# PSUM bank reassignment and reordered hand-over from the first feed-forward phase to the second WKV phase

A Trainium2 kernel in raw Bass, reviewed for correctness before it was run.

## The reference

~~~python
import numpy as np
import jax
import jax.numpy as jnp
def _softmax(x, axis=-1):
    return jax.nn.softmax(x, axis=axis)
def _gelu(x):
    return jax.nn.gelu(x, approximate=True)
def _silu(x):
    return jax.nn.silu(x)
def _sigmoid(x):
    return jax.nn.sigmoid(x)
def _layernorm(x, axis=-1, eps=1e-05):
    m = jnp.mean(x, axis=axis, keepdims=True)
    v = jnp.var(x, axis=axis, keepdims=True)
    return (x - m) / jnp.sqrt(v + eps)
def _scatter_add(tgt, idx, src, axis=0):
    return tgt.at[idx].add(src)
def _segment_sum(src, seg, n):
    return jax.ops.segment_sum(src, seg, n)
kernel_name = 'mk_flamingo_gated_d2_seqx_r8_4bec26'
def setup_inputs(seed: int=0):
    np.random.seed(seed)
    _w = jnp.asarray
    def _rec_inputs():
        import jax
        import jax.numpy as jnp
        _rk = jax.random.key(seed)
        x = 0.000341 + 1 * jax.random.normal(jax.random.fold_in(_rk, 1), (8, 128, 256), jnp.float32)
        _lenS = 128 - jax.random.randint(jax.random.fold_in(_rk, 7), (8,), 0, max(1, 128 // 4) + 1, jnp.int32)
        _lenS2 = 128 - jax.random.randint(jax.random.fold_in(_rk, 8), (8,), 0, max(1, 128 // 4) + 1, jnp.int32)
        _ctx_2048P = jax.random.normal(jax.random.fold_in(_rk, 11), (8, 16, 256), jnp.float32)
        _ctx_2048c = jax.random.dirichlet(jax.random.fold_in(_rk, 511), 0.3 * jnp.ones((16,), jnp.float32), (8, 128))
        _ctx_2048t = jnp.einsum('bsk,bkd->bsd', _ctx_2048c, _ctx_2048P)
        _ctx_2048t = _ctx_2048t * jax.lax.rsqrt(jnp.mean(jnp.square(_ctx_2048t)) + 1e-12) * 0.953939
        ctx_2048 = -1.47943e-05 + 1.00017 * (_ctx_2048t + 0.3 * jax.random.normal(jax.random.fold_in(_rk, 611), (8, 128, 256), jnp.float32))
        _g = jax.random.normal(jax.random.fold_in(_rk, 9001), (2, 2), jnp.float32)
        _g = jnp.sign(_g) * jnp.maximum(jnp.abs(_g), 1.0) + (_g == 0) * 1.0
        g_xattn = _g[0]
        g_ffn = _g[1]
        return (x, ctx_2048, g_xattn, g_ffn)
    x, ctx_2048, g_xattn, g_ffn = _rec_inputs()
    def _L0_xattn_setup():
        import jax, jax.numpy as jnp
        import numpy as np
        def _wkv(time_decay, time_first, k, v):
            w = -jnp.exp(time_decay)
            u = time_first
            B, T, C = k.shape
            aa = jnp.zeros((B, C), dtype=k.dtype)
            bb = jnp.zeros((B, C), dtype=k.dtype)
            pp = jnp.full((B, C), -1e+38, dtype=k.dtype)
            def step(carry, kv_t):
                aa, bb, pp = carry
                kt, vt = kv_t
                ww = u + kt
                q = jnp.maximum(pp, ww)
                e1 = jnp.exp(pp - q)
                e2 = jnp.exp(ww - q)
                y_t = (e1 * aa + e2 * vt) / (e1 * bb + e2)
                ww2 = pp + w
                q2 = jnp.maximum(ww2, kt)
                e1b = jnp.exp(ww2 - q2)
                e2b = jnp.exp(kt - q2)
                new_carry = (e1b * aa + e2b * vt, e1b * bb + e2b, q2)
                return (new_carry, y_t)
            ks = jnp.transpose(k, (1, 0, 2))
            vs = jnp.transpose(v, (1, 0, 2))
            _, ys = jax.lax.scan(step, (aa, bb, pp), (ks, vs))
            return jnp.transpose(ys, (1, 0, 2))
        key = jax.random.key(seed)
        k1, k2, k3, k4 = jax.random.split(key, 4)
        B, T, C = (8, 128, 256)
        return {'batch_size': B, 'seq_len': T, 'embedding_dim': C, 'time_decay': jax.random.normal(k1, (C,), dtype=jnp.float32), 'time_first': jax.random.normal(k2, (C,), dtype=jnp.float32), 'k': jax.random.normal(k3, (B, T, C), dtype=jnp.float32), 'v': jax.random.normal(k4, (B, T, C), dtype=jnp.float32)}
    _L0_xattn_all = _L0_xattn_setup()
    _L0_xattn_in = {k: v for k, v in _L0_xattn_all.items() if k in ('time_decay', 'time_first')}
    del _L0_xattn_all
    def _L0_ffn_setup():
        import jax, jax.numpy as jnp
        import numpy as np
        EPS = 1e-06
        def rmsnorm(x):
            return x * jax.lax.rsqrt(jnp.mean(x * x, axis=-1, keepdims=True) + EPS)
        def activation_quant(x):
            scale = 127.0 / jnp.clip(jnp.max(jnp.abs(x), axis=-1, keepdims=True), 1e-05, None)
            return jnp.clip(jnp.round(x * scale), -128, 127) / scale
        def weight_quant(w):
            scale = 1.0 / jnp.clip(jnp.mean(jnp.abs(w)), 1e-05, None)
            return jnp.clip(jnp.round(w * scale), -1, 1) / scale
        def ste(x, q):
            return x + jax.lax.stop_gradient(q - x)
        def bitlinear(x, w):
            xn = rmsnorm(x)
            xq = ste(xn, activation_quant(xn))
            wq = ste(w, weight_quant(w))
            return jnp.einsum('bsd,hd->bsh', xq, wq)
        key = jax.random.key(seed)
        k1, k2, k3, k4 = jax.random.split(key, 4)
        d_model, hidden = (256, 1024)
        x = jax.random.normal(k1, (4, 256, d_model), dtype=jnp.float32)
        w_gate = jax.random.normal(k2, (hidden, d_model), dtype=jnp.float32) * 0.02
        w_up = jax.random.normal(k3, (hidden, d_model), dtype=jnp.float32) * 0.02
        w_down = jax.random.normal(k4, (d_model, hidden), dtype=jnp.float32) * 0.02
        return {'x': x, 'w_gate': w_gate, 'w_up': w_up, 'w_down': w_down}
    _L0_ffn_all = _L0_ffn_setup()
    _L0_ffn_in = {k: v for k, v in _L0_ffn_all.items() if k in ('w_gate', 'w_up', 'w_down')}
    del _L0_ffn_all
    def _L1_xattn_setup():
        import jax, jax.numpy as jnp
        import numpy as np
        B_DIM, T_DIM, C_DIM = (16, 128, 256)
        def _wkv(w, u, k, v):
            Bn, Tn, Cn = k.shape
            NEG_INF = jnp.float32(-1e+38)
            def step(carry, kv_t):
                p, q, o = carry
                kt, vt = kv_t
                no = jnp.maximum(o, u + kt)
                A = jnp.exp(o - no)
                E = jnp.exp(u + kt - no)
                y = (A * p + E * vt) / (A * q + E)
                no2 = jnp.maximum(w + o, kt)
                A2 = jnp.exp(w + o - no2)
                E2 = jnp.exp(kt - no2)
                return ((A2 * p + E2 * vt, A2 * q + E2, no2), y)
            init = (jnp.zeros((Bn, Cn), k.dtype), jnp.zeros((Bn, Cn), k.dtype), jnp.full((Bn, Cn), NEG_INF, k.dtype))
            kT = jnp.moveaxis(k, 1, 0)
            vT = jnp.moveaxis(v, 1, 0)
            _, yT = jax.lax.scan(step, init, (kT, vT))
            return jnp.moveaxis(yT, 0, 1)
        key = jax.random.key(seed)
        k1, k2, k3, k4 = jax.random.split(key, 4)
        w = -jnp.exp(jax.random.normal(k1, (C_DIM,), jnp.float32))
        u = jax.random.normal(k2, (C_DIM,), jnp.float32)
        k = jax.random.normal(k3, (B_DIM, T_DIM, C_DIM), jnp.float32)
        v = jax.random.normal(k4, (B_DIM, T_DIM, C_DIM), jnp.float32)
        return {'B': B_DIM, 'T': T_DIM, 'C': C_DIM, 'w': w, 'u': u, 'k': k, 'v': v}
    _L1_xattn_all = _L1_xattn_setup()
    _L1_xattn_in = {k: v for k, v in _L1_xattn_all.items() if k in ('w', 'u')}
    del _L1_xattn_all
    def _L1_ffn_setup():
        import jax, jax.numpy as jnp
        import numpy as np
        QMAX = 127.0
        EPS = 1e-08
        def _quant_dequant(v, axis):
            scale = jnp.max(jnp.abs(v), axis=axis, keepdims=True) / QMAX
            scale = jnp.maximum(scale, EPS)
            q = jnp.clip(jnp.round(v / scale), -QMAX, QMAX)
            return q * scale
        def _ste(v, axis):
            return v + jax.lax.stop_gradient(_quant_dequant(v, axis) - v)
        key = jax.random.key(seed)
        k1, k2, k3 = jax.random.split(key, 3)
        H, I = (256, 704)
        x = jax.random.normal(k1, (4, 256, H), dtype=jnp.float32)
        w_gate_up = jax.random.normal(k2, (2 * I, H), dtype=jnp.float32) * H ** (-0.5)
        w_down = jax.random.normal(k3, (H, I), dtype=jnp.float32) * I ** (-0.5)
        return {'x': x, 'w_gate_up': w_gate_up, 'w_down': w_down}
    _L1_ffn_all = _L1_ffn_setup()
    _L1_ffn_in = {k: v for k, v in _L1_ffn_all.items() if k in ('w_gate_up', 'w_down')}
    del _L1_ffn_all
    return {'x': x, 'ctx_2048': ctx_2048, 'g_xattn': g_xattn, 'g_ffn': g_ffn, 'L0_xattn_time_decay': _L0_xattn_in['time_decay'], 'L0_xattn_time_first': _L0_xattn_in['time_first'], 'L0_ffn_w_gate': _L0_ffn_in['w_gate'], 'L0_ffn_w_up': _L0_ffn_in['w_up'], 'L0_ffn_w_down': _L0_ffn_in['w_down'], 'L1_xattn_w': _L1_xattn_in['w'], 'L1_xattn_u': _L1_xattn_in['u'], 'L1_ffn_w_gate_up': _L1_ffn_in['w_gate_up'], 'L1_ffn_w_down': _L1_ffn_in['w_down']}
def reference(x, ctx_2048, g_xattn, g_ffn, L0_xattn_time_decay, L0_xattn_time_first, L0_ffn_w_gate, L0_ffn_w_up, L0_ffn_w_down, L1_xattn_w, L1_xattn_u, L1_ffn_w_gate_up, L1_ffn_w_down):
    import jax
    import jax.numpy as jnp
    def _L0_xattn_ref(batch_size, seq_len, embedding_dim, time_decay, time_first, k, v):
        import jax, jax.numpy as jnp
        import numpy as np
        def _wkv(time_decay, time_first, k, v):
            w = -jnp.exp(time_decay)
            u = time_first
            B, T, C = k.shape
            aa = jnp.zeros((B, C), dtype=k.dtype)
            bb = jnp.zeros((B, C), dtype=k.dtype)
            pp = jnp.full((B, C), -1e+38, dtype=k.dtype)
            def step(carry, kv_t):
                aa, bb, pp = carry
                kt, vt = kv_t
                ww = u + kt
                q = jnp.maximum(pp, ww)
                e1 = jnp.exp(pp - q)
                e2 = jnp.exp(ww - q)
                y_t = (e1 * aa + e2 * vt) / (e1 * bb + e2)
                ww2 = pp + w
                q2 = jnp.maximum(ww2, kt)
                e1b = jnp.exp(ww2 - q2)
                e2b = jnp.exp(kt - q2)
                new_carry = (e1b * aa + e2b * vt, e1b * bb + e2b, q2)
                return (new_carry, y_t)
            ks = jnp.transpose(k, (1, 0, 2))
            vs = jnp.transpose(v, (1, 0, 2))
            _, ys = jax.lax.scan(step, (aa, bb, pp), (ks, vs))
            return jnp.transpose(ys, (1, 0, 2))
        assert seq_len <= 128
        return _wkv(time_decay, time_first, k, v)
    def _L0_ffn_ref(x, w_gate, w_up, w_down):
        import jax, jax.numpy as jnp
        import numpy as np
        EPS = 1e-06
        def rmsnorm(x):
            return x * jax.lax.rsqrt(jnp.mean(x * x, axis=-1, keepdims=True) + EPS)
        def activation_quant(x):
            scale = 127.0 / jnp.clip(jnp.max(jnp.abs(x), axis=-1, keepdims=True), 1e-05, None)
            return jnp.clip(jnp.round(x * scale), -128, 127) / scale
        def weight_quant(w):
            scale = 1.0 / jnp.clip(jnp.mean(jnp.abs(w)), 1e-05, None)
            return jnp.clip(jnp.round(w * scale), -1, 1) / scale
        def ste(x, q):
            return x + jax.lax.stop_gradient(q - x)
        def bitlinear(x, w):
            xn = rmsnorm(x)
            xq = ste(xn, activation_quant(xn))
            wq = ste(w, weight_quant(w))
            return jnp.einsum('bsd,hd->bsh', xq, wq)
        gate = jax.nn.silu(bitlinear(x, w_gate))
        up = bitlinear(x, w_up)
        return bitlinear(gate * up, w_down)
    def _L1_xattn_ref(B, T, C, w, u, k, v):
        import jax, jax.numpy as jnp
        import numpy as np
        B_DIM, T_DIM, C_DIM = (16, 128, 256)
        def _wkv(w, u, k, v):
            Bn, Tn, Cn = k.shape
            NEG_INF = jnp.float32(-1e+38)
            def step(carry, kv_t):
                p, q, o = carry
                kt, vt = kv_t
                no = jnp.maximum(o, u + kt)
                A = jnp.exp(o - no)
                E = jnp.exp(u + kt - no)
                y = (A * p + E * vt) / (A * q + E)
                no2 = jnp.maximum(w + o, kt)
                A2 = jnp.exp(w + o - no2)
                E2 = jnp.exp(kt - no2)
                return ((A2 * p + E2 * vt, A2 * q + E2, no2), y)
            init = (jnp.zeros((Bn, Cn), k.dtype), jnp.zeros((Bn, Cn), k.dtype), jnp.full((Bn, Cn), NEG_INF, k.dtype))
            kT = jnp.moveaxis(k, 1, 0)
            vT = jnp.moveaxis(v, 1, 0)
            _, yT = jax.lax.scan(step, init, (kT, vT))
            return jnp.moveaxis(yT, 0, 1)
        return _wkv(w, u, k, v)
    def _L1_ffn_ref(x, w_gate_up, w_down):
        import jax, jax.numpy as jnp
        import numpy as np
        QMAX = 127.0
        EPS = 1e-08
        def _quant_dequant(v, axis):
            scale = jnp.max(jnp.abs(v), axis=axis, keepdims=True) / QMAX
            scale = jnp.maximum(scale, EPS)
            q = jnp.clip(jnp.round(v / scale), -QMAX, QMAX)
            return q * scale
        def _ste(v, axis):
            return v + jax.lax.stop_gradient(_quant_dequant(v, axis) - v)
        I = w_down.shape[1]
        xq = _ste(x, axis=-1)
        w1q = _ste(w_gate_up, axis=-1)
        gate_up = jnp.einsum('bsh,oh->bso', xq, w1q)
        gate, up = (gate_up[..., :I], gate_up[..., I:])
        h = jax.nn.silu(gate) * up
        hq = _ste(h, axis=-1)
        w2q = _ste(w_down, axis=-1)
        return jnp.einsum('bsi,oi->bso', hq, w2q)
    x = x + jnp.tanh(g_xattn[0]) * _L0_xattn_ref(8, 128, 256, L0_xattn_time_decay, L0_xattn_time_first, _layernorm(x, axis=-1), ctx_2048)
    x = x + jnp.tanh(g_ffn[0]) * _L0_ffn_ref(_layernorm(x, axis=-1), L0_ffn_w_gate, L0_ffn_w_up, L0_ffn_w_down)
    x = x + jnp.tanh(g_xattn[1]) * _L1_xattn_ref(8, 128, 256, L1_xattn_w, L1_xattn_u, _layernorm(x, axis=-1), ctx_2048)
    x = x + jnp.tanh(g_ffn[1]) * _L1_ffn_ref(_layernorm(x, axis=-1), L1_ffn_w_gate_up, L1_ffn_w_down)
    return x
_drawn_inputs = setup_inputs
def setup_inputs(seed=0):
    import zlib
    import numpy as np
    out = dict(_drawn_inputs(seed))
    spreads = {'g_ffn': (-1.0, 0.2)}
    factors = {}
    for name, (base, spread) in spreads.items():
        noise = np.random.default_rng([zlib.crc32(name.encode()), seed]).standard_normal(out[name].shape)
        drawn = base * np.exp(spread * noise) if base else spread * noise
        out[name] = jnp.asarray(drawn.astype(out[name].dtype))
    for name, factor in factors.items():
        out[name] = (out[name] * factor).astype(out[name].dtype)
    return out
~~~

## The kernel before

This version passed the check below.

Parts that the change does not touch are left out, as marked.

~~~python
import numpy as np
import concourse.bass as bass
from concourse import mybir
from contextlib import ExitStack
def flamingo_gated_kernel(nc, x_in, ctx_t, chan, eye, w0, w1_gu, w1_dn, scales, out):
    f32, f16, bf16 = mybir.dt.float32, mybir.dt.float16, mybir.dt.bfloat16
    ALU, ACT, AX = mybir.AluOpType, mybir.ActivationFunctionType, mybir.AxisListType
    B, T, C = x_in.shape
    NCH = C // 128
    TP = T + 1
    W2 = NCH * TP
    HID0 = w0.shape[2] // NCH
    NJ0 = HID0 // 128
    PH = w1_gu.shape[0]
    NJ1 = w1_gu.shape[2]
    HID1 = PH * NJ1
    HALF0, HALF1 = HID0 // 2, HID1 // 2
    ROUND = float(3 * 2 ** 22)
    MAGIC = ROUND + 0x6600
    OFF = -1536.0
    QMAX = 127.0
    LN_EPS = 1e-5
    RMS_EPS = 1e-6
    MIN0 = 1e-5
    MIN1 = 1e-8
    L = B
    ctx = ExitStack()
    with ctx:
        def sb(name, shape, dt=f32):
            return ctx.enter_context(nc.sbuf_tensor(name, shape, dt))
        def pb(name, shape, dt=f32):
            return ctx.enter_context(nc.psum_tensor(name, shape, dt))
        def sem(name):
            return ctx.enter_context(nc.semaphore(name))
        X = sb("X", [128, B, C])
        V = sb("V", [128, B, NCH, TP])
        CH = sb("CH", [128, 12])
        I32 = sb("I32", [128, 128])
        I16 = sb("I16", [128, 128], f16)
        ones = sb("ones", [128, 2 * T])
        minus_half = sb("minus_half", [128, 1])
# ... lines 42 to 45 left out
        W0q = sb("W0q", [128, 3, NCH * HID0], bf16)
        W1 = sb("W1", [PH, 2, NJ1, C])
        W1m = sb("W1m", [PH, 2, 2, C])
        W1q = sb("W1q", [128, NCH * 2, PH, NJ1], bf16)
        D1 = sb("D1", [128, NCH, HID1])
        D1m = sb("D1m", [128, NCH, HID1])
        D1q = sb("D1q", [PH, NJ1, C], bf16)
        S1 = sb("S1", [PH, 2 * NJ1])
        R1 = sb("R1", [PH, 2 * NJ1])
        SD = sb("SD", [128, NCH])
        RD = sb("RD", [128, NCH])
# ... lines 57 to 60 left out
        UAB = sb("UAB", [128, 2, 2, NCH])
        AB = sb("AB", [128, 2, 2, 2, NCH])
        DIA = sb("DIA", [128, 2, 2, 2, NCH, 128])
        gate = sb("gate", [128, 4])
        DEC = sb("DEC", [128, 2, 2, NCH, TP])
# ... lines 66 to 72 left out
        MV = sb("MV", [128, 2, 2])
        VE = sb("VE", [128, 2, 1])
        RSTD = sb("RSTD", [128, 2, 1])
        K = sb("K", [128, 2, C])
        EG = sb("EG", [128, 2, 2, NCH * TP])
        SC = sb("SC", [128, 2, 2, NCH * TP])
        LN = sb("LN", [128, 2, C])
        R0 = sb("R0", [128, 2, C])
        NR = sb("NR", [128, 2, 2, C])
        Y = sb("Y", [128, 2, C])
        FST6 = sb("FST6", [128, 2, 6])
        FMV = sb("FMV", [128, 2, 2])
        XC = sb("XC", [128, 2, C])
        AX1 = sb("AX1", [128, 2, 1])
        RX1 = sb("RX1", [128, 2, 1])
        QS1 = sb("QS1", [128, 2, 1])
        P1 = sb("P1", [128, 2, 8])
        P2 = sb("P2", [128, 2, 8])
        QX = sb("QX", [128, 2, C])
        XQ = sb("XQ", [128, 2, C], bf16)
        GS = sb("GS", [128, 2, HALF1])
        US = sb("US", [128, 2, HALF1])
        SIL = sb("SIL", [128, 2, HALF0])
        H = sb("H", [128, 2, HID0])
        SQ = sb("SQ", [128, HID0])
        SS = sb("SS", [128, 2, 1])
        AX2 = sb("AX2", [128, 2, 1])
        RX2 = sb("RX2", [128, 2, 1])
        QS2 = sb("QS2", [128, 2, 1])
        HM = sb("HM", [128, 2, HID0])
        HQ = sb("HQ", [128, 2, NJ0, 128], bf16)
        OS = sb("OS", [128, 2, C])
        pP = [pb(f"pP{h}", [128, 2, 512]) for h in range(2)]
        pT = pb("pT", [128, 512])
        pO = pb("pO", [128, 512])
        pH32 = pb("pH32", [128, 2, C])
        pW = pb("pW", [128, 2, C])
        pH = pH32[:, :, :].rearrange("p k c -> p (k c)").bitcast(f16).rearrange("p (j n) -> p j n", j=NJ0)
        pT16 = pT[:, :].bitcast(f16)
        pK = [pT, pO]
        pND = [pH32, pW]
        pB = [pP[h][:, 0, :].bitcast(f16) for h in range(2)]
        pD = [pP[h][:, 1, :].bitcast(f16) for h in range(2)]
        s_chan, s_eye, s_x0, s_xr, s_v, s_vr, s_w1, s_d1, s_out = map(sem, (
            "chan_loaded", "eye_loaded", "x_first_loaded", "x_rest_loaded", "v_first_loaded", "v_rest_loaded",
            "w1_loaded", "d1_loaded", "out_stored"))
        s_w0 = [sem(f"w0_loaded_{name}") for name in ("gate", "up", "down")]
        s_pads, s_cst, s_ones, s_u, s_wexp, s_d, s_dec, s_gate, s_ab, s_gab, s_dia, s_i16, s_magic = map(sem, (
            "pads_set", "pool_constants", "ones_set", "u_split", "w_exp", "decay_exp", "decay_tiles", "gates_tanh",
            "ab_exp", "ab_gated", "ab_diagonals", "eye16_ready", "magic_set"))
        s_abs, s_wsum, s_wtot, s_wmean, s_wscale, s_wworth, s_wA, s_w0q = map(sem, (
            "w0_abs", "w0_partial", "w0_total", "w0_mean", "w0_scale", "w0_worth", "w0_rounded",
            "w0_ternary"))
        s_wB = sem("w0_down_rounded")
        s_amx, s_scl, s_rcp, s_sout, s_sin = map(sem, (
            "w1_rowmax", "w1_rowscale", "w1_recip", "scales_stored", "scales_loaded"))
        s_w1m, s_w1t, s_w1q, s_d1m, s_d1t, s_d1q = map(sem, (
            "w1_rounded", "w1_transposed", "w1_quantised", "d1_rounded", "d1_transposed", "d1_quantised"))
        s_bn, s_mv, s_ve, s_rstd, s_k, s_kT, s_exp, s_ev, s_scan, s_nd, s_ln, s_r0, s_nr, s_y = map(sem, (
            "bn_done", "meanvar_ready", "var_eps", "rstd_ready", "k_ready", "kT_ready", "exp_ready", "ev_ready",
            "scan_done", "numden_ready", "ln_den", "recip_guess", "newton_residue", "y_ready"))
        s_xw = [sem(f"x_updated_wkv{layer}") for layer in range(2)]
        s_xf = [sem(f"x_updated_ffn{layer}") for layer in range(2)]
        s_fbn, s_fmv, s_xc, s_ax1, s_rx1, s_qs1, s_qx, s_xT, s_xq, s_mm, s_gs, s_sil, s_us, s_h = map(sem, (
            "ffn_bn_done", "ffn_meanvar", "x_centred", "x_absmax", "x_recip_absmax", "x_quant_scale", "x_rounded",
            "x_transposed", "x_quantised", "gateup_ready", "gate_scaled", "silu_ready", "up_scaled", "h_ready"))
        s_ax2, s_rx2, s_qs2, s_sq, s_hma, s_hmb, s_hT, s_hq, s_dn, s_os = map(sem, (
            "h_absmax", "h_recip_absmax", "h_quant_scale", "h_sumsq", "h_rounded_act", "h_rounded_pool",
            "h_transposed", "h_quantised", "down_ready", "down_scaled"))
        s_var, s_rg, s_m1, s_unit, s_usq, s_ms, s_hr, s_rg2, s_m2, s_deq = map(sem, (
            "x_var_eps", "x_rstd_over_guard", "x_magnitude", "x_unit", "x_unit_squared", "h_mean_square", "h_rrms",
            "h_unit_over_guard", "h_magnitude", "down_unit"))
        s_pausev, s_pausep = sem("vector_pauses"), sem("pool_pauses")
        block = ctx.enter_context(nc.Block())
        EDGE = 3
        def phases(eng, steps):
            for k, step in enumerate(steps):
                for i in range(EDGE):
                    if k:
                        steps[k - 1](L + i, L + i)
                    step(i, i)
                step(EDGE, EDGE)
                with eng.Fori(EDGE + 1, L - 1, 2) as s:
                    step(s, 4)
                    step(s + 1, 5)
            for i in range(EDGE):
                steps[-1](L + i, L + i)
        def has(m, lag):
            return 0 <= m - lag < L
        @block.sync
        def _(sp):
            xv = x_in.rearrange("b t c -> t b c")
            sp.dma_start(CH[:, :], chan).then_inc(s_chan, 16)
            sp.dma_start(X[:, 0:2, :], xv[:, 0:2, :]).then_inc(s_x0, 16)
            sp.dma_start(I32[:, :], eye).then_inc(s_eye, 16)
            sp.dma_start(V[:, 0:2, :, :], ctx_t[:, 0:2, :, :]).then_inc(s_v, 16)
            sp.dma_start(X[:, 2:B, :], xv[:, 2:B, :]).then_inc(s_xr, 16)
            sp.dma_start(V[:, 2:B, :, :], ctx_t[:, 2:B, :, :]).then_inc(s_vr, 16)
            for w in range(3):
                sp.dma_start(W0[:, w, :], w0[:, w, :]).then_inc(s_w0[w], 16)
            sp.dma_start(W1[:, :, :, :], w1_gu).then_inc(s_w1, 16)
            sp.dma_start(D1[:, :, :], w1_dn).then_inc(s_d1, 16)
            ng = 2 * HID1
            sp.wait_ge(s_scl, 2)
            sp.dma_start(scales[0:ng].rearrange("(h p j) -> p h j", h=2, j=NJ1),
                         S1[:, :].rearrange("p (h j) -> p h j", h=2)).then_inc(s_sout, 16)
            sp.dma_start(scales[ng:ng + C].rearrange("(p c) -> p c", c=NCH), SD[:, :]).then_inc(s_sout, 16)
# ... lines 180 to 183 left out
            for b in range(B):
                sp.wait_ge(s_xf[1], b + 1)
                sp.dma_start(out[b, :, :], X[:, b, :]).then_inc(s_out, 16)
            sp.wait_ge(s_out, 16 * B)
        @block.gpsimd
        def _(pool):
# ... lines 190 to 195 left out
            def wkv(layer):
                def step(s, m):
# ... lines 198 to 205 left out
                    if has(m, 1):
                        p, t = (m - 1) % 2, s - 1 + layer * L
                        if layer == 0 and m == 1:
                            pool.wait_ge(s_v, 16)
                        if layer == 0 and m == 3:
                            pool.wait_ge(s_vr, 16)
                        v = V[:, s - 1, :, :].rearrange("p c t -> p (c t)")
# ... lines 213 to 219 left out
            def ffn(layer):
                G = MIN0 if layer == 0 else MIN1 * QMAX
# ... lines 222 to 235 left out
                def step(s, m):
                    if layer == 0 and m == 0:
                        pool.wait_ge(s_wworth, 1)
                    if has(m, 2) and layer == 0:
                        p, t = (m - 2) % 2, s - 2
                        q = P2[:, p, :]
# ... lines 242 to 252 left out
                    if has(m, 0):
# ... lines 254 to 261 left out
                        g.tensor_tensor(q[:, 1:2], q[:, 0:1], minus_half[:, :], ALU.pow).then_inc(s_rg, 1)
                    if has(m, 2) and layer == 0:
                        p, t = (m - 2) % 2, s - 2
                        pool.wait_ge(s_qs2, t + 1)
                        pool.sem_inc(s_pausep, 1)
                        g.tensor_scalar(HM[:, p, HALF0:HID0], H[:, p, HALF0:HID0], QS2[:, p, :], MAGIC, ALU.mult,
                                        ALU.add).then_inc(s_hmb, 1)
                    if has(m, 1) and layer == 1:
                        p, t = (m - 1) % 2, s - 1 + L
                        for h in range(2):
# ... lines 272 to 285 left out
                        pool.wait_ge(s_m1, t + 1)
                        if layer == 0:
                            g.tensor_tensor(q[:, 5:6], q[:, 2:3], wworth[:, 0:1], ALU.mult)
                            g.tensor_tensor(q[:, 6:7], q[:, 2:3], wworth[:, 1:2], ALU.mult).then_inc(s_unit, 1)
                            pool.wait_ge(s_unit, t + 1)
                            pool.sem_inc(s_pausep, 1)
                            g.tensor_scalar(q[:, 7:8], q[:, 6:7], q[:, 6:7], G * G / HID0, ALU.mult, ALU.mult).then_inc(s_usq, 1)
                        else:
                            g.tensor_tensor(q[:, 5:6], q[:, 2:3], wworth[:, 4:5], ALU.mult)
                            g.tensor_tensor(q[:, 6:7], q[:, 2:3], wworth[:, 5:6], ALU.mult).then_inc(s_unit, 1)
                return step
            def with_weights(step):
                def both(s, m):
                    step(s, m)
                    if m == 0:
                        pool.wait_ge(s_wscale, 1)
                        pool.sem_inc(s_pausep, 1)
                        g.tensor_scalar(W0[:, 2, :], W0[:, 2, :], wscale[:, 2:3], ROUND, ALU.mult,
                                        ALU.add).then_inc(s_wB, 1)
                return both
            def with_d1(step):
                def both(s, m):
                    step(s, m)
                    if m == 1:
                        pool.wait_ge(s_rcp, 2)
                        pool.wait_ge(s_d1, 16)
                        for c in range(NCH):
                            g.tensor_scalar(D1m[:, c, :], D1[:, c, :], RD[:, c:c + 1], MAGIC, ALU.mult,
                                            ALU.add).then_inc(s_d1m, 1)
                return both
            phases(pool, [wkv(0), with_weights(ffn(0)), with_d1(wkv(1)), ffn(1)])
        @block.scalar
        def _(act):
            a = nc.scalar
            act.wait_ge(s_chan, 16)
            a.activation(wexp[:, :], CH[:, 0:2], ACT.Exp).then_inc(s_wexp, 1)
            act.wait_ge(s_wexp, 1)
            a.activation(dec[:, 0, :], wexp[:, :], ACT.Exp, scale=-1.0)
            a.activation(dec[:, 1, :], CH[:, 4:6], ACT.Exp).then_inc(s_d, 1)
            a.activation(gate[:, 0:2], CH[:, 8:10], ACT.Tanh, scale=-1.0)
            a.activation(gate[:, 2:4], CH[:, 10:12], ACT.Tanh).then_inc(s_gate, 1)
            act.wait_ge(s_u, 1)
            a.activation(AB[:, :, 0, :, :], UAB[:, :, :, :], ACT.Exp).then_inc(s_ab, 1)
            def wkv(layer, weights):
                def step(s, m):
                    if m == 0:
                        a.preload_act_table_set("natural_log_exp_and_others")
                    if m == 1:
                        act.wait_ge(s_pads, 1)
                    if has(m, 1):
                        p, t = (m - 1) % 2, s - 1 + layer * L
                        act.wait_ge(s_kT, t + 1)
                        a.activation(EG[:, p, 1, :].rearrange("p (c t) -> p c t", c=NCH)[:, :, 1:TP],
                                     pK[p][:, 0:C].rearrange("p (c t) -> p c t", c=NCH), ACT.Exp).then_inc(s_exp, 1)
                    weights(s, m)
                    if has(m, 2):
                        p, t = (m - 2) % 2, s - 2 + layer * L
                        act.wait_ge(s_nd, t + 1)
                        a.activation(LN[:, p, :], pND[p][:, 1, :], ACT.Ln).then_inc(s_ln, 1)
                        act.wait_ge(s_ln, t + 1)
                        a.activation(R0[:, p, :], LN[:, p, :], ACT.Exp, scale=-1.0).then_inc(s_r0, 1)
                return step
            def abs_piece(s, m):
                if 3 <= m < 9:
                    if m == 3:
                        act.wait_ge(s_w0[0], 16)
                        act.wait_ge(s_w0[1], 16)
                    if m == 5:
                        act.wait_ge(s_w0[2], 16)
                    w = W0[:, :, :].rearrange("p m n -> p (m n)")
                    a.activation(absdump[:, :], w[:, bass.ds((s - 3) * HID0, HID0)], ACT.Abs,
                                 accum_out=wabs[:, bass.ds(s - 3, 1)]).then_inc(s_abs, 1)
            def w1_block(s, m):
                if has(m, 1):
                    p = (m - 1) % 2
                    act.wait_ge(s_w1t, s)
                    src = pB[p][:, 0:4 * PH].rearrange("q (a n) -> q a n", a=4)
                    a.activation(W1q[:, :, :, bass.ds(s - 1, 1)].rearrange("q a n j -> q a (n j)"), src, ACT.Copy,
                                 bias=OFF).then_inc(s_w1q, 1)
                if m == 3:
                    for c in range(NCH):
                        act.wait_ge(s_d1t, c + 1)
                        a.activation(D1q[:, :, c:C:NCH], pD[c][0:PH, :].rearrange("q (j n) -> q j n", j=NJ1),
                                     ACT.Copy, bias=OFF).then_inc(s_d1q, 1)
                if has(m, 0):
                    p = m % 2
                    if m == 0:
                        act.wait_ge(s_rcp, 1)
                        act.wait_ge(s_magic, 1)
                    for h in range(2):
                        last = a.activation(W1m[:, p, h, :], W1[:, h, s, :], ACT.Identity,
                                            scale=R1[:, bass.ds(s + h * NJ1, 1)], bias=magic[0:PH, :])
                    last.then_inc(s_w1m, 1)
            def ffn(layer):
                half = HALF0 if layer == 0 else HALF1
                def silu(s, m, h):
                    if has(m, 1):
                        p, t = (m - 1) % 2, s - 1 + layer * L
                        act.wait_ge(s_unit, t + 1)
                        if layer == 0:
                            act.wait_ge(s_mm, 2 * t + h + 1)
                            src = pP[h][:, 0, 0:half]
                        else:
                            act.wait_ge(s_gs, 2 * (s - 1) + h + 1)
                            src = GS[:, h, :]
                        a.activation(SIL[:, h, 0:half], src, ACT.Silu, scale=P1[:, p, 5:6]).then_inc(s_sil, 1)
                def h_round(s, m):
                    if has(m, 2):
                        p, t = (m - 2) % 2, s - 2 + layer * L
                        n = HALF0 if layer == 0 else HID1
                        act.wait_ge(s_qs2, t + 1)
                        a.activation(HM[:, p, 0:n], H[:, p, 0:n], ACT.Copy, scale=QS2[:, p, :], bias=MAGIC).then_inc(s_hma, 1)
                def x_round(s, m):
                    if has(m, 0):
                        p, t = m % 2, s + layer * L
                        act.wait_ge(s_qs1, t + 1)
                        a.activation(QX[:, p, :], XC[:, p, :], ACT.Copy, scale=QS1[:, p, :], bias=MAGIC).then_inc(s_qx, 1)
                def h_evacuate(s, m):
                    if has(m, 2):
                        p, t = (m - 2) % 2, s - 2 + layer * L
                        k = 128 if layer == 0 else PH
                        act.wait_ge(s_hT, t + 1)
                        a.activation(HQ[0:k, p, :, :], pH[0:k, :, :], ACT.Copy, bias=OFF).then_inc(s_hq, 1)
                def h_squares(s, m):
                    if has(m, 1) and layer == 0:
                        p, t = (m - 1) % 2, s - 1
                        act.wait_ge(s_h, 2 * t + 2)
                        a.activation(SQ[:, :], H[:, p, :], ACT.Square, accum_out=SS[:, p, :]).then_inc(s_sq, 1)
                def step(s, m):
# ... lines 415 to 424 left out
            def w0_sign(w):
                if w < 2:
                    act.wait_ge(s_wA, w + 1)
                else:
                    act.wait_ge(s_wB, 1)
                a.activation(W0q[:, w, :], W0[:, w, :], ACT.Sign, bias=unround[:, :]).then_inc(s_w0q, 1)
            def with_w0(step):
                def both(s, m):
# ... lines 433 to 439 left out
                return both
            phases(act, [wkv(0, abs_piece), with_w0(ffn(0)), wkv(1, w1_block), ffn(1)])
        @block.vector
        def _(dve):
# ... lines 444 to 451 left out
            def wkv(layer):
                def step(s, m):
# ... lines 454 to 458 left out
                    if has(m, 0):
# ... lines 460 to 465 left out
                        else:
                            dve.wait_ge(s_xf[0], s + 1)
                        v.bn_stats(ST6[:, p, :], X[:, s, :]).then_inc(s_bn, 1)
                    if has(m, 2):
# ... lines 470 to 477 left out
                    if has(m, 0):
# ... lines 479 to 481 left out
                        v.bn_aggr(MV[:, p, :], ST6[:, p, :]).then_inc(s_mv, 1)
                        if layer == 0 and m == 0:
                            consts()
                    if has(m, 3):
                        p, t = (m - 3) % 2, s - 3 + layer * L
                        dve.wait_ge(s_r0, t + 1)
                        v.tensor_tensor(NR[:, p, :, :], pND[p][:, :, :], R0[:, p, None, :].to_broadcast([128, 2, C]),
                                        ALU.mult).then_inc(s_nr, 1)
                    if has(m, 3):
                        p, t = (m - 3) % 2, s - 3 + layer * L
                        dve.wait_ge(s_nr, t + 1)
                        v.scalar_tensor_tensor(out=Y[:, p, :], in0=NR[:, p, 1, :], scalar=-2.0, in1=NR[:, p, 0, :],
                                               op0=ALU.add, op1=ALU.mult).then_inc(s_y, 1)
                    if layer == 0 and m == 2:
                        constants(1)
                return step
            def constants(layer):
                for c in range(NCH):
                    last = v.tensor_scalar(DEC[:, layer, :, c, 2:TP],
                                           ones[:, 0:2 * (TP - 2)].rearrange("p (k t) -> p k t", k=2),
                                           dec[:, layer, c:c + 1], None, ALU.mult)
                last.then_inc(s_dec, 1)
                for kind in range(2):
                    for term in range(2):
                        for c in range(NCH):
                            last = v.tensor_scalar(DIA[:, layer, kind, term, c, :], I32[:, :],
                                                   AB[:, layer, kind, term, c:c + 1], None, ALU.mult)
                last.then_inc(s_dia, 1)
            def consts():
                dve.wait_ge(s_gate, 1)
                dve.wait_ge(s_ab, 1)
                for layer in range(2):
                    last = v.tensor_scalar(AB[:, layer, 1, :, :], AB[:, layer, 0, :, :], gate[:, layer:layer + 1],
                                           None, ALU.mult)
                last.then_inc(s_gab, 1)
                dve.wait_ge(s_ones, 1)
                dve.wait_ge(s_cst, 1)
# ... lines 519 to 523 left out
            def ffn(layer):
# ... lines 525 to 558 left out
                def x_evacuate(s, m):
                    if has(m, 1):
                        p, t = (m - 1) % 2, s - 1 + layer * L
                        dve.wait_ge(s_xT, t + 1)
                        v.tensor_scalar(XQ[:, p, :], pT16[:, 0:C], OFF, None, ALU.add).then_inc(s_xq, 1)
                def gate_scaled(s, m, h):
                    if has(m, 1):
                        p, t = (m - 1) % 2, s - 1 + L
                        if m == 1 and h == 0:
                            dve.wait_ge(s_sin, 32)
                        dve.wait_ge(s_mm, 2 * t + h + 1)
                        v.tensor_tensor(GS[:, h, :], pP[h][:, 0, 0:half], S1b[:, h, :], ALU.mult).then_inc(s_gs, 1)
                def up_scaled(s, m, h):
                    if has(m, 1):
                        v.tensor_tensor(US[:, h, :], pP[h][:, 1, 0:half], S1b[:, 2 + h, :], ALU.mult).then_inc(s_us, 1)
                def product(s, m, h):
                    if has(m, 1):
# ... lines 576 to 579 left out
                        dve.wait_ge(s_sil, 2 * t + h + 1)
                        v.tensor_tensor(H[:, p, h * half:(h + 1) * half], SIL[:, h, 0:half], pP[h][:, 1, 0:half],
                                        ALU.mult).then_inc(s_h, 1)
                def h_absmax(s, m):
# ... lines 584 to 600 left out
                def down_scaled(s, m):
                    if has(m, 3) and layer == 1:
                        p, t = (m - 3) % 2, s - 3 + L
                        dve.wait_ge(s_dn, t + 1)
                        v.tensor_tensor(OS[:, p, :], pO[:, 0:C], SDb[:, :], ALU.mult).then_inc(s_os, 1)
                def residual(s, m):
                    if has(m, 3):
# ... lines 608 to 611 left out
                        else:
                            dve.wait_ge(s_os, s - 3 + 1)
                        o = pO[:, 0:C] if layer == 0 else OS[:, p, :]
                        v.scalar_tensor_tensor(out=X[:, s - 3, :], in0=o, scalar=P2[:, p, 4:5], in1=X[:, s - 3, :],
                                               op0=ALU.mult, op1=ALU.add).then_inc(s_xf[layer], 1)
                def step(s, m):
                    stats(s, m)
# ... lines 619 to 649 left out
            def w1_scales():
                dve.wait_ge(s_amx, NJ1)
                v.tensor_scalar(S1[:, :], S1[:, :], 1.0 / QMAX, MIN1, ALU.mult, ALU.max).then_inc(s_scl, 1)
                dve.wait_ge(s_scl, 1)
                v.reciprocal(R1[:, :], S1[:, :]).then_inc(s_rcp, 1)
            def d1_scales():
                dve.wait_ge(s_d1, 16)
                v.tensor_reduce(SD[:, :], D1[:, :, :], AX.X, ALU.max, apply_absolute_value=True).then_inc(s_amx, 1)
                dve.wait_ge(s_amx, NJ1 + 1)
                v.tensor_scalar(SD[:, :], SD[:, :], 1.0 / QMAX, MIN1, ALU.mult, ALU.max).then_inc(s_scl, 1)
                dve.wait_ge(s_scl, 2)
                v.reciprocal(RD[:, :], SD[:, :]).then_inc(s_rcp, 1)
            def w0_means():
# ... lines 663 to 665 left out
                dve.wait_ge(s_wtot, 1)
                v.tensor_scalar(wmean[:, :], pP[0][:, 0, 0:3], 1.0 / (HID0 * C), 1e-5, ALU.mult, ALU.max).then_inc(s_wmean, 1)
                dve.wait_ge(s_wmean, 1)
                v.reciprocal(wscale[:, :], wmean[:, :]).then_inc(s_wscale, 1)
# ... lines 670 to 681 left out
                        w0_round(0)
                        w0_round(1)
                    step(s, m)
                return both
            def with_scales(step):
                def both(s, m):
                    step(s, m)
                    w1_rowmax(s, m)
                    if m == L:
                        w1_scales()
                    if m == L + 1:
                        d1_scales()
                return both
            phases(dve, [wkv(0), with_scales(with_weights(ffn(0))), wkv(1), ffn(1)])
        @block.tensor
        def _(pe):
            n = nc.tensor
            pe.wait_ge(s_eye, 16)
            pe.wait_ge(s_i16, 1)
            def wkv(layer, weights):
                def step(s, m):
                    if has(m, 1):
                        p, t = (m - 1) % 2, s - 1 + layer * L
                        if layer == 1 and m == 2:
                            pe.wait_ge(s_xf[0], L)
                        pe.wait_ge(s_k, t + 1)
                        for c in range(NCH):
                            last = n.transpose(pK[p][:, c * 128:(c + 1) * 128], K[:, p, c * 128:(c + 1) * 128], I32[:, :])
                        last.then_inc(s_kT, 1)
                    if has(m, 2):
                        p, t = (m - 2) % 2, s - 2 + layer * L
                        if m == 2:
                            pe.wait_ge(s_dia, layer + 1)
                        pe.wait_ge(s_scan, t + 1)
                        for kind in (1, 0):
                            for c in range(NCH):
                                o = pND[p][:, kind, c * 128:(c + 1) * 128]
                                n.matmul(o, SC[:, p, kind, c * TP:c * TP + T], DIA[:, layer, 1 - kind, 0, c, :],
                                         start=True, stop=False)
                                last = n.matmul(o, EG[:, p, kind, c * TP + 1:(c + 1) * TP],
                                                DIA[:, layer, 1 - kind, 1, c, :], start=False, stop=True)
                        last.then_inc(s_nd, 1)
                    weights(s, m)
                return step
            def w1_block(s, m):
                if has(m, 0):
                    p = m % 2
                    if m == 0:
                        pe.wait_ge(s_h, 2 * L)
                    if m >= 2:
                        pe.wait_ge(s_w1q, s - 1)
                    pe.wait_ge(s_w1m, s + 1)
                    low = W1m[:, p, :, :].rearrange("p h c -> p (h c)").bitcast(f16)
                    for c in range(NCH):
                        for h in range(2):
                            o = (c * 2 + h) * PH
                            i = 2 * (h * C + c * 128)
                            last = n.transpose(pB[p][:, o:o + PH], low[:, i:i + 256:2], I16[0:PH, 0:PH])
                    last.then_inc(s_w1t, 1)
                if m == 2:
                    for c in range(NCH):
                        pe.wait_ge(s_d1m, c + 1)
                        low = D1m[:, c, :].bitcast(f16)
                        for j in range(NJ1):
                            last = n.transpose(pD[c][0:PH, j * 128:(j + 1) * 128], low[:, 2 * j * PH:2 * (j + 1) * PH:2],
                                               I16[:, :])
                        last.then_inc(s_d1t, 1)
            def ffn(layer):
                half = HALF0 if layer == 0 else HALF1
                nj, k = (NJ0, 128) if layer == 0 else (NJ1, PH)
                def weight(kind, c, h):
                    if layer == 0:
                        o = c * HID0 + h * half
                        return W0q[:, kind, o:o + half]
                    w = W1q[:, c * 2 + kind, :, :].rearrange("p n j -> p (n j)")
                    return w[:, h * half:(h + 1) * half]
                def down(j):
                    return W0q[:, 2, j * C:(j + 1) * C] if layer == 0 else D1q[:, j, :]
                def step(s, m):
                    if has(m, 1):
                        p, t = (m - 1) % 2, s - 1 + layer * L
                        if layer == 0 and m == 1:
                            pe.wait_ge(s_w0q, 2)
                            pe.wait_ge(s_wmean, 1)
                        if layer == 1 and m == 1:
                            pe.wait_ge(s_w1q, NJ1)
                            pe.wait_ge(s_d1q, NCH)
                        pe.wait_ge(s_xq, t + 1)
                        for h in range(2):
                            if m > 1:
                                pe.wait_ge(s_h, 2 * t + h - 1)
                            for kind in range(2):
                                for c in range(NCH):
                                    last = n.matmul(pP[h][:, kind, 0:half], XQ[:, p, c * 128:(c + 1) * 128],
                                                    weight(kind, c, h), start=c == 0, stop=c == NCH - 1)
                            last.then_inc(s_mm, 1)
                    if has(m, 3):
                        p, t = (m - 3) % 2, s - 3 + layer * L
                        pe.wait_ge(s_hq, t + 1)
                        if m > 3:
                            pe.wait_ge(s_xf[layer], s - 3)
                        if layer == 0 and m == 3:
                            pe.wait_ge(s_w0q, 3)
                        for j in range(nj):
                            last = n.matmul(pO[:, 0:C], HQ[0:k, p, j, :], down(j), start=j == 0, stop=j == nj - 1)
                        last.then_inc(s_dn, 1)
                    if has(m, 2):
                        p, t = (m - 2) % 2, s - 2 + layer * L
                        pe.wait_ge(s_hma, t + 1)
                        low = HM[:, p, :].bitcast(f16)
                        for j in range(nj):
                            if layer == 0 and j == nj // 2:
                                pe.wait_ge(s_hmb, t + 1)
                            last = n.transpose(pH[0:k, j, :], low[:, 2 * j * k:2 * (j + 1) * k:2], I16[:, :])
                        last.then_inc(s_hT, 1)
                    if has(m, 0):
                        p, t = m % 2, s + layer * L
                        pe.wait_ge(s_qx, t + 1)
                        low = QX[:, p, :].bitcast(f16)
                        for c in range(NCH):
                            last = n.transpose(pT16[:, c * 128:(c + 1) * 128], low[:, c * 256:(c + 1) * 256:2], I16[:, :])
                        last.then_inc(s_xT, 1)
                return step
            def with_w0(step):
                def both(s, m):
                    if m == 0:
                        pe.wait_ge(s_wsum, 1)
                        n.matmul(pP[0][:, 0, 0:3], ones[:, 0:128], wsum[:, :], start=True, stop=True).then_inc(s_wtot, 1)
                    step(s, m)
                return both
            phases(pe, [wkv(0, lambda s, m: None), with_w0(ffn(0)), wkv(1, w1_block), ffn(1)])
def kernel(**inputs):
    import concourse.bacc as bacc
# ... lines 815 to 839 left out
    args = [nc.dram_tensor(k, v.shape, mybir.dt.from_np(v.dtype), kind="ExternalInput").ap() for k, v in data.items()]
    out = nc.dram_tensor("out", a["x"].shape, mybir.dt.float32, kind="ExternalOutput").ap()
    scales = nc.dram_tensor("scales", (2 * hid1 + width,), mybir.dt.float32, kind="Internal").ap()
# ... lines 843 to 846 left out
~~~

## The change

The change lets the second WKV phase start while the last two chunks of the first feed-forward phase drain. In the hand-over, steps 1 and 2 of `wkv(1)` are now issued before `ffn(0)` steps 9 and 10 on every engine. To make that possible, `pK[1]` and `pND[0]` leave the banks used by the down projection and the hidden transposes and move into the two "up" banks of `pP`, which are idle by then. The second down-weight transposes move into `pH`, one column half after the other, and the related waits, the D1 rounding step and the activation-table preload shift to match.

~~~diff
--- before.py
+++ after.py
@@ -104,16 +104,15 @@
         OS = sb("OS", [128, 2, C])
         pP = [pb(f"pP{h}", [128, 2, 512]) for h in range(2)]
         pT = pb("pT", [128, 512])
         pO = pb("pO", [128, 512])
-        pH32 = pb("pH32", [128, 2, C])
+        pH = pb("pH", [128, NJ0, 128], f16)
         pW = pb("pW", [128, 2, C])
-        pH = pH32[:, :, :].rearrange("p k c -> p (k c)").bitcast(f16).rearrange("p (j n) -> p j n", j=NJ0)
         pT16 = pT[:, :].bitcast(f16)
-        pK = [pT, pO]
-        pND = [pH32, pW]
+        pK = [pT, pP[1][:, 1, :]]
+        pND = [pP[0][:, 1, :].rearrange("p (k c) -> p k c", k=2), pW]
         pB = [pP[h][:, 0, :].bitcast(f16) for h in range(2)]
-        pD = [pP[h][:, 1, :].bitcast(f16) for h in range(2)]
+        pD = pH[:, :, :].rearrange("p j n -> p (j n)")
         s_chan, s_eye, s_x0, s_xr, s_v, s_vr, s_w1, s_d1, s_out = map(sem, (
             "chan_loaded", "eye_loaded", "x_first_loaded", "x_rest_loaded", "v_first_loaded", "v_rest_loaded",
             "w1_loaded", "d1_loaded", "out_stored"))
         s_w0 = [sem(f"w0_loaded_{name}") for name in ("gate", "up", "down")]
@@ -147,11 +146,15 @@
         EDGE = 3
         def phases(eng, steps):
             for k, step in enumerate(steps):
                 for i in range(EDGE):
+                    new_first = k == 2 and i > 0
+                    if new_first:
+                        step(i, i)
                     if k:
                         steps[k - 1](L + i, L + i)
-                    step(i, i)
+                    if not new_first:
+                        step(i, i)
                 step(EDGE, EDGE)
                 with eng.Fori(EDGE + 1, L - 1, 2) as s:
                     step(s, 4)
                     step(s + 1, 5)
@@ -305,9 +308,9 @@
                 return both
             def with_d1(step):
                 def both(s, m):
                     step(s, m)
-                    if m == 1:
+                    if m == 2:
                         pool.wait_ge(s_rcp, 2)
                         pool.wait_ge(s_d1, 16)
                         for c in range(NCH):
                             g.tensor_scalar(D1m[:, c, :], D1[:, c, :], RD[:, c:c + 1], MAGIC, ALU.mult,
@@ -327,9 +330,9 @@
             act.wait_ge(s_u, 1)
             a.activation(AB[:, :, 0, :, :], UAB[:, :, :, :], ACT.Exp).then_inc(s_ab, 1)
             def wkv(layer, weights):
                 def step(s, m):
-                    if m == 0:
+                    if m == layer:
                         a.preload_act_table_set("natural_log_exp_and_others")
                     if m == 1:
                         act.wait_ge(s_pads, 1)
                     if has(m, 1):
@@ -361,13 +364,8 @@
                     act.wait_ge(s_w1t, s)
                     src = pB[p][:, 0:4 * PH].rearrange("q (a n) -> q a n", a=4)
                     a.activation(W1q[:, :, :, bass.ds(s - 1, 1)].rearrange("q a n j -> q a (n j)"), src, ACT.Copy,
                                  bias=OFF).then_inc(s_w1q, 1)
-                if m == 3:
-                    for c in range(NCH):
-                        act.wait_ge(s_d1t, c + 1)
-                        a.activation(D1q[:, :, c:C:NCH], pD[c][0:PH, :].rearrange("q (j n) -> q j n", j=NJ1),
-                                     ACT.Copy, bias=OFF).then_inc(s_d1q, 1)
                 if has(m, 0):
                     p = m % 2
                     if m == 0:
                         act.wait_ge(s_rcp, 1)
@@ -375,8 +373,13 @@
                     for h in range(2):
                         last = a.activation(W1m[:, p, h, :], W1[:, h, s, :], ACT.Identity,
                                             scale=R1[:, bass.ds(s + h * NJ1, 1)], bias=magic[0:PH, :])
                     last.then_inc(s_w1m, 1)
+                if m == 3:
+                    for c in range(NCH):
+                        act.wait_ge(s_d1t, c + 1)
+                        a.activation(D1q[:, :, c:C:NCH], pD[0:PH, :].rearrange("q (j n) -> q j n", j=NJ1),
+                                     ACT.Copy, bias=OFF).then_inc(s_d1q, 1)
             def ffn(layer):
                 half = HALF0 if layer == 0 else HALF1
                 def silu(s, m, h):
                     if has(m, 1):
@@ -701,10 +704,8 @@
             def wkv(layer, weights):
                 def step(s, m):
                     if has(m, 1):
                         p, t = (m - 1) % 2, s - 1 + layer * L
-                        if layer == 1 and m == 2:
-                            pe.wait_ge(s_xf[0], L)
                         pe.wait_ge(s_k, t + 1)
                         for c in range(NCH):
                             last = n.transpose(pK[p][:, c * 128:(c + 1) * 128], K[:, p, c * 128:(c + 1) * 128], I32[:, :])
                         last.then_inc(s_kT, 1)
@@ -737,14 +738,16 @@
                             o = (c * 2 + h) * PH
                             i = 2 * (h * C + c * 128)
                             last = n.transpose(pB[p][:, o:o + PH], low[:, i:i + 256:2], I16[0:PH, 0:PH])
                     last.then_inc(s_w1t, 1)
-                if m == 2:
+                if m == 3:
                     for c in range(NCH):
                         pe.wait_ge(s_d1m, c + 1)
+                        if c:
+                            pe.wait_ge(s_d1q, c)
                         low = D1m[:, c, :].bitcast(f16)
                         for j in range(NJ1):
-                            last = n.transpose(pD[c][0:PH, j * 128:(j + 1) * 128], low[:, 2 * j * PH:2 * (j + 1) * PH:2],
+                            last = n.transpose(pD[0:PH, j * 128:(j + 1) * 128], low[:, 2 * j * PH:2 * (j + 1) * PH:2],
                                                I16[:, :])
                         last.then_inc(s_d1t, 1)
             def ffn(layer):
                 half = HALF0 if layer == 0 else HALF1
~~~

## The check

The check is the build for the chip, then a run in the instruction-level simulator with its race detector on. The run must end, and the outputs must be finite and agree with the reference within bounds. The ways it can end:

A. it passes
B. a data race: two accesses to the same memory (SBUF, PSUM or DRAM) that nothing orders, a PSUM bank conflict among them
C. a semaphore race: a wait that different increments can meet, or an increment or clear that is not ordered with a wait and can change what the wait sees
D. deadlock or hang: instructions wait on each other for ever, whether the build finds the cycle, the simulator stops, or the run times out
E. NaN or inf turns up in an output or on the way
F. wrong values: finite, but they differ from the reference by more than the check allows
G. a read of memory that was never written or still holds another tile's data, or an access out of bounds
H. the build refuses the kernel: no space, an operand or instruction that the hardware rules do not allow, or a check of the builder such as low-precision accumulation
I. the chip stops the program with an error

## The review, before the run

Sizes: L = 8, C = 256, NCH = 2, NJ0 = 8, and HID1 = 704. The code ties NJ1 to L, so NJ1 = 8 and PH = 88. PSUM still fills eight banks: 2 + 2 + 1 + 1 + 1 + 1. `pH` as `[128, NJ0, 128]` f16 is exactly 2 KiB.

**New order on every engine.** ffn0(8), wkv1(0), wkv1(1), ffn0(9), wkv1(2), ffn0(10), wkv1(3). A cycle across these steps needs a wait on something produced later in this list.
- `s_rcp` reaches 2 in `d1_scales`, run by the vector engine at ffn0(9). The pool's D1 rounding now waits for it at m == 2, which comes after.
- The `s_xf[0] >= L` wait on PE at m == 2 would now deadlock, because chunk 7's residual is in ffn0(10). It is removed.
- `wkv(1)` statistics need `s_xf[0] >= s + 1`, at most 3 by wkv1(2). Six residuals are done after ffn0(8).
- `w1_block` at m == 0 needs `s_rcp >= 1` and `s_h >= 16`, both from ffn0(8).

**pP "up" banks, entering layer 1.** PE passes `pe.wait_ge(s_h, 2 * L)` in wkv1(0). All 16 products have then read gate and up. `pK[1]` and `pND[0]` are first written in wkv1(2), so both are safe.

**pP "up" banks, entering a feed-forward phase.** This is the place that deserves the least trust.
- `pND[0]` was last read by the vector engine's `NR` for chunk 6, at wkv(9). PE overwrites it at ffn(1) after `pe.wait_ge(s_xq, t + 1)`. That increment comes from `x_evacuate`, which follows wkv(9) on the vector engine, and `Y` there has already waited on `s_nr`. The scalar engine's `Ln` read precedes `NR` through `s_ln` and `s_r0`.
- `pK[1]` chunk 7 is read by `Exp`. PE waits for chunk 7's `s_scan` at wkv(9), before ffn(1), and the scan depends on `Exp` through the pool's product. The scan's own wait is left out of the listing, but this chain already protected `pK` in steady state.

**pO.** It now serves only the down projection. Chunk 7 waits `s_xf[0] >= 7`. Layer 1's first write at ffn1(3) follows chunk 7's residual, because the vector engine waits `s_xf[0] >= 8` in wkv1(7), long before the `s_xq` values that PE needs.

**pT.** PE waited `s_xq >= 8` in ffn0(8), so chunk 7's x transposes are evacuated before K chunk 0 is written.

**pH as pD.** PE waits `s_hq >= 8` in ffn0(10), then transposes D1 half 0 in wkv1(3). Half 1 waits `pe.wait_ge(s_d1q, c)` with c = 1, so the scalar engine has emptied half 0. ffn1(1) waits `s_d1q >= 2` before ffn1(2) reuses the bank.

**Scalar engine at m == 3.** PE needs `s_w1m >= 4` before it reaches the D1 transposes. The scalar code issues that `W1m` block before waiting on `s_d1t`, so the moved block avoids a cycle. `s_d1t` and `s_d1q` each have one incrementing engine and total 2.

**PSUM bits.** In the ND groups each `start=True` matmul is followed at once by its accumulating partner. No other PE write to that bank comes between them. `pB` and the moved buffers sit in different banks of `pP`.

**SBUF.** The overlapped phases use separate tiles (K, EG, SC, MV against XC, H, HM, HQ). X chunks 6 and 7 are not read by WKV until their `s_xf[0]` waits.

**Activation tables.** The last Silu of layer 0 is in ffn0(8). The preload at m == 1 precedes the first `Exp`. Between the two only Identity runs, and ffn0(9) uses only Copy; the Trainium skill's ScalarE activation page says such cheap functions are in every table set.

**Shapes.** `pND[0]` is 512 columns viewed as 2 × 256. `pD[0:PH, :]` viewed as 8 × 128 matches `D1q[:, :, c:C:NCH]`. Values are unchanged.

The remaining risk lies in the lines left out.

Chances: A 88%, B 5%, C 1%, D 3%, E 0.5%, F 1%, G 0.5%, H 0.8%, I 0.2%.

Forecast: A

## The result

The version passed the check.

## An earlier try

An earlier version of this change deadlocked:

~~~text
DeadlockException: Deadlock detected!
simulate(): machine quiescent with 5 timeline(s) still parked — deadlock:
  core 0 I-1562: parked on SemWait { wait: SyncWait { sync_type: semaphore, id: 172, ant_name: Some("gateup_ready"), wait_mode: sem_ge_imm, wait_value: Some(15), wait_reg: None }, receive_overhead_ns: 11 }
  core 0 I-2244: parked on SemWait { wait: SyncWait { sync_type: semaphore, id: 176, ant_name: Some("h_ready"), wait_mode: sem_ge_imm, wait_value: Some(16), wait_reg: None }, receive_overhead_ns: 12 }
  core 0 I-379: parked on SemWait { wait: SyncWait { sync_type: semaphore, id: 179, ant_name: Some("h_quant_scale"), wait_mode: sem_ge_imm, wait_value: Some(7), wait_reg: None }, receive_overhead_ns: 8 }
  core 0 I-64: parked on SemWait { wait: SyncWait { sync_type: semaphore, id: 135, ant_name: Some("w1_rowscale"), wait_mode: sem_ge_imm, wait_value: Some(2), wait_reg: None }, receive_overhead_ns: 0 }
  core 0 I-894: parked on SemWait { wait: SyncWait { sync_type: semaphore, id: 136, ant_name: Some("w1_recip"), wait_mode: sem_ge_imm, wait_value: Some(1), wait_reg: None }, receive_overhead_ns: 4 }
  Core 0: DVE waits for PE, PE waits for PL, PL waits for DVE.
[cut]
~~~

From that version to this one:

~~~diff
--- before.py
+++ after.py
@@ -99,26 +99,25 @@
         AX2 = sb("AX2", [128, 2, 1])
         RX2 = sb("RX2", [128, 2, 1])
         QS2 = sb("QS2", [128, 2, 1])
         HM = sb("HM", [128, 2, HID0])
         HQ = sb("HQ", [128, 2, NJ0, 128], bf16)
         OS = sb("OS", [128, 2, C])
         pP = [pb(f"pP{h}", [128, 2, 512]) for h in range(2)]
         pT = pb("pT", [128, 512])
         pO = pb("pO", [128, 512])
-        pH32 = pb("pH32", [128, 2, C])
+        pH = pb("pH", [128, NJ0, 128], f16)
         pW = pb("pW", [128, 2, C])
-        pH = pH32[:, :, :].rearrange("p k c -> p (k c)").bitcast(f16).rearrange("p (j n) -> p j n", j=NJ0)
         pT16 = pT[:, :].bitcast(f16)
         pK = [pT, pP[1][:, 1, :]]
-        pND = [pH32, pW]
+        pND = [pP[0][:, 1, :].rearrange("p (k c) -> p k c", k=2), pW]
         pB = [pP[h][:, 0, :].bitcast(f16) for h in range(2)]
-        pD = pP[0][:, 1, :].bitcast(f16)
+        pD = pH[:, :, :].rearrange("p j n -> p (j n)")
         s_chan, s_eye, s_x0, s_xr, s_v, s_vr, s_w1, s_d1, s_out = map(sem, (
             "chan_loaded", "eye_loaded", "x_first_loaded", "x_rest_loaded", "v_first_loaded", "v_rest_loaded",
             "w1_loaded", "d1_loaded", "out_stored"))
         s_w0 = [sem(f"w0_loaded_{name}") for name in ("gate", "up", "down")]
         s_pads, s_cst, s_ones, s_u, s_wexp, s_d, s_dec, s_gate, s_ab, s_gab, s_dia, s_i16, s_magic = map(sem, (
             "pads_set", "pool_constants", "ones_set", "u_split", "w_exp", "decay_exp", "decay_tiles", "gates_tanh",
             "ab_exp", "ab_gated", "ab_diagonals", "eye16_ready", "magic_set"))
         s_abs, s_wsum, s_wtot, s_wmean, s_wscale, s_wworth, s_wA, s_w0q = map(sem, (
             "w0_abs", "w0_partial", "w0_total", "w0_mean", "w0_scale", "w0_worth", "w0_rounded",
@@ -142,23 +141,24 @@
         s_var, s_rg, s_m1, s_unit, s_usq, s_ms, s_hr, s_rg2, s_m2, s_deq = map(sem, (
             "x_var_eps", "x_rstd_over_guard", "x_magnitude", "x_unit", "x_unit_squared", "h_mean_square", "h_rrms",
             "h_unit_over_guard", "h_magnitude", "down_unit"))
         s_pausev, s_pausep = sem("vector_pauses"), sem("pool_pauses")
         block = ctx.enter_context(nc.Block())
         EDGE = 3
         def phases(eng, steps):
             for k, step in enumerate(steps):
                 for i in range(EDGE):
-                    if k == 2:
+                    new_first = k == 2 and i > 0
+                    if new_first:
                         step(i, i)
                     if k:
                         steps[k - 1](L + i, L + i)
-                    if k != 2:
+                    if not new_first:
                         step(i, i)
                 step(EDGE, EDGE)
                 with eng.Fori(EDGE + 1, L - 1, 2) as s:
                     step(s, 4)
                     step(s + 1, 5)
             for i in range(EDGE):
                 steps[-1](L + i, L + i)
         def has(m, lag):
             return 0 <= m - lag < L
~~~

## Which parts matter

Each of these was run through the same check:

- the change without its part at lines 365 to 369 (from `if m == 3:`) of the kernel before: was refused by the build ("IndexError: too many indices for AP: access pattern is 1-dimensional, but 2 were indexed /   line 449, in _: phases(act, [wkv(0, abs_piece), with_w0(ffn(0)), wkv(1, w1_block), ffn(1)]) /   line 157, in phases: step(EDGE, EDGE)")
- the change without its part at lines 379 to 379 (from `def ffn(layer):`) of the kernel before: deadlocked ("DeadlockException: Deadlock detected! / simulate(): machine quiescent with 23 timeline(s) still parked — deadlock: /   core 0 I-1679: parked on SemWait { wait: SyncWait { sync_type: semaphore, id: 152, ant_name: Some("ev_ready"), wait_mode: sem_ge_reg, wait_value: None, wait_reg: Some("DVE_tmp_1629") }, receive_overhead_ns: 7 }")
- the change without its part at lines 705 to 746 (from `if layer == 1 and m == 2:`) of the kernel before: was refused by the build ("IndexError: too many indices for AP: access pattern is 1-dimensional, but 2 were indexed /   line 815, in _: phases(pe, [wkv(0, lambda s, m: None), with_w0(ffn(0)), wkv(1, w1_block), ffn(1)]) /   line 152, in phases: step(i, i)")

## Why

**Step order.** In `phases`, `new_first = k == 2 and i > 0` gives this order on each engine that calls `phases`: ffn0(8), wkv1(0), wkv1(1), ffn0(9), wkv1(2), ffn0(10), wkv1(3).

The earlier try ran wkv1(0) before ffn0(8) and deadlocked. On PE, `pe.wait_ge(s_h, 2 * L)` in `w1_block` (`h_ready`, 16) then stood before the chunk 7 gate and up matmuls of ffn0(8). Those matmuls are what raise `gateup_ready` to 15, and the vector engine, by the tool's "DVE waits for PE", was parked on that value, ahead of the chunk 7 products that would complete `h_ready`.

The other parked waits fit the same order:
- The scalar engine waited for `w1_recip` 1, which `w1_scales` gives at m == L, in ffn0(8).
- The pool waited for `h_quant_scale` 7, that is chunk 6 in ffn0(8).
- The sync engine waited for `w1_rowscale` 2, which `d1_scales` completes in ffn0(9).

The tool's summary puts the pool between PE and the vector engine. The printed layer 0 `product` raises `s_h` on the vector engine, and the listing does not explain that link.

That try also had `pND[0]` in the `pH` bank and `pD` in `pP`. The deadlock came first, so it does not judge that layout.

**"Up" banks of `pP`.** `pND[0]` and `pK[1]` now live there. Entering layer 1, `pe.wait_ge(s_h, 2 * L)` covers all 16 products, and both tiles are first written in wkv1(2).

Entering a feed-forward phase, PE waits `pe.wait_ge(s_xq, t + 1)`. The vector engine reaches that increment only after wkv(9), where `Y` has waited on `s_nr` for the last read of `pND[0]`. For chunk 7 in `pK[1]`, PE waits for `s_scan` in wkv(9). The review traces that scan back to `Exp`, partly through lines left out.

**`pO`.** It no longer serves as `pK[1]`, so PE's `pe.wait_ge(s_xf[0], L)` at m == 2 could go. By reading, keeping it would close a cycle: chunk 7's residual needs the down matmul that PE issues in ffn0(10), after wkv1(2). Not run.

**`pH` as `pD`.** PE waits `s_hq` >= 8 in ffn0(10) before the D1 transposes of wkv1(3). Half 1 then waits `pe.wait_ge(s_d1q, c)`. Before ffn(1) uses `pH` again at m == 2, PE waits `s_d1q` >= NCH at m == 1.

With the scalar block that raises `s_d1q` left out entirely, the run deadlocked, as it should: nothing else raises that semaphore. The one parked wait printed is on `ev_ready`, so the PE wait itself is inferred.

**Place of the scalar block.** It had to follow `W1m`. At m == 3, PE needs `s_w1m` >= 4 before it reaches the D1 transposes. Had the scalar engine waited for `s_d1t` first, each would wait for the other. Not run: the version that kept the old block was refused for `pD[c]`, now a 1-dimensional access pattern.

**D1 rounding.** At m == 2 it follows `d1_scales`, which runs in ffn0(9). Whether the old m == 1 would only stall or would close a cycle depends on lines left out. Not run.

**Sums.** In `pND[0]`, each `start=True` matmul is followed at once by its accumulating partner. Clearing the bank's written-bits therefore cuts no open sum.

**Not settled.** Two of the three partial versions failed at build over indexing, so they say nothing about ordering. No run isolates the bank moves, the dropped `s_xf` wait, the D1 shift or the table preload.

## On a chip

The pass was in the simulator, so a run on a chip is still open: the Trainium skill's PSUM page says two engines on one bank and quadrant at once raise an error, and here the semaphore chains read from the code are what keep them apart. Whether the moved `preload_act_table_set` leaves the right table active on the chip is also not shown; the Trainium skill's ScalarE activation page says a missing function gives wrong results without a fault.

## The review in hindsight

The forecast was right. The deciding step was to write out the interleaved order of the seven steps and test each wait against it. Its line "`w1_block` at m == 0 needs `s_rcp >= 1` and `s_h >= 16`, both from ffn0(8)" names two waits that the earlier try left parked when wkv1(0) came before ffn0(8).

The review also saw that the old `s_xf[0]` wait would now deadlock. It saw that `W1m` must be issued before the wait on `s_d1t`, and that half 1 of D1 is held back by `s_d1q`. The run without the scalar block agrees with that last dependence, since nothing then raises `s_d1q`; the other two points remain readings.

It gave the "up" banks entering a feed-forward phase the least trust, and closed `pND[0]` with `s_xq`, `s_nr` and `s_ln`. For `pK[1]` it leaned on the scan's own wait and said that line was left out. No flaw that bears on the outcome shows, though "Between the two only Identity runs" passes over the `Square` in `h_squares`: for chunk 7 it waits for `s_h` 16 and so follows the last Silu.

## What to carry to other kernels

When a change lets the next phase start before the last one has drained, write the new step order per engine and place each wait against the step that raises its semaphore; here the order at i = 0 explains the earlier try's deadlock, though that try also differed in where `pND[0]` and `pD` lay. When two buffers become one, look for a wait that hands it back between uses, and for a block on the other engine that still raises that semaphore. A partial version that the build refuses over a changed shape says nothing about ordering.
